# A change to a kernel

A Trainium2 kernel in Tile. Each change is traced through the code before it is run; then its result is given, and at the end why.

## The inputs

From the reference program:

~~~python
kernel_name = 'mk_flamingo_gated_d1_seqx_r4_b0d138'
~~~

The reference program's inputs, by name, type and shape:

~~~text
x: float32 [2, 512, 1024]
ctx_4096: float32 [2, 1024, 1024]
g_xattn: float32 [1]
g_ffn: float32 [1]
L0_xattn_x1_scale: float32 [1]
L0_xattn_x1_zp: float32 [1]
L0_xattn_x2_scale: float32 [1]
L0_xattn_x2_zp: float32 [1]
L0_ffn_gate_t: int32 [3584, 1024]
L0_ffn_up_t: int32 [3584, 1024]
L0_ffn_down_t: int32 [1024, 3584]
L0_ffn_gate_s: float32 [3584]
L0_ffn_up_s: float32 [3584]
L0_ffn_down_s: float32 [1024]
~~~

## The kernel

This version passes the check below.

~~~python
from contextlib import ExitStack
import concourse.bass as bass
import concourse.tile as tile
from concourse import bass_isa, mybir
from concourse.bass import ts
from concourse.masks import make_identity
from concourse._compat import with_exitstack
F32 = mybir.dt.float32
F16 = mybir.dt.float16
I16 = mybir.dt.int16
I32 = mybir.dt.int32
AF = mybir.ActivationFunctionType
ALU = mybir.AluOpType
PSUM = bass.MemoryType.PSUM
P = 128
B, S, H, FF = 2, 512, 1024, 3584
KC = H // P
KH = KC // 2
NFC = FF // P
NP = NFC // 2
NT = S // P
NH = H // 512
GROUP = 2
GROUPS = (((0, 1, 2, 3),), ((0, 1), (2, 3)))
LN1 = ("vgvg", "gvgv")
LN2 = ("vgvg", "aaaa")
BANKS = {"ps": 5, "po": 3}
UNITS = {"d2": 10, "hc": 16, "s2": 5, "t2": 12}
NPRE = 3
QMAX = 255.0
MAGIC = 12582912.0
CS = 32.0
EPS = 1e-5
XS = 256.0
@with_exitstack
def tile_flamingo_gated(
    ctx: ExitStack,
    tc: tile.TileContext,
    x: bass.AP,
    ctx_in: bass.AP,
    scal: bass.AP,
    gu_t: bass.AP,
    down_t: bass.AP,
    gu_s: bass.AP,
    down_s: bass.AP,
    out: bass.AP,
):
    nc = tc.nc
    const = ctx.enter_context(tc.tile_pool(name="const", bufs=1))
    main = ExitStack()
    blk = main.enter_context(tc.tile_pool(name="blk", bufs=B * NT))
    xp = main.enter_context(tc.tile_pool(name="xp", bufs=1))
    wp = main.enter_context(tc.tile_pool(name="wp", bufs=3))
    up_ = main.enter_context(tc.tile_pool(name="up", bufs=1))
    ps = main.enter_context(tc.tile_pool(name="ps", bufs=1, space=PSUM))
    drp = ctx.enter_context(tc.tile_pool(name="drp", bufs=1, space=bass.MemoryType.DRAM))
    x2d = drp.tile([B, S, H], F32, tag="x2d", name="x2d")
    def bank(name, shape=(P, 512), dtype=F32, tag="ps"):
        return ps.tile(list(shape), dtype, tag=tag, name=name, bufs=BANKS[tag])
    def unit(name, shape=(P, 512), dtype=F32, tag="t2"):
        return up_.tile(list(shape), dtype, tag=tag, name=name, bufs=UNITS[tag])
    sc = const.tile([P, 6], F32, tag="sc", name="sc")
    nc.sync.dma_start(out=sc, in_=scal.partition_broadcast(P))
    ep_pool = tc.tile_pool(name="ep", bufs=4)
    ep = ep_pool.__enter__()
    xt, cr = [], {}
    for b in range(B):
        for i in range(NT):
            t = blk.tile([P, H], F32, tag="blk", name=f"x{b}_{i}")
            nc.sync.dma_start(out=t, in_=x[b, ts(i, P), :])
            xt.append(t)
        for k in range(KC):
            t = ep.tile([P, H], F32, tag="cr", name=f"cr_{b}_{k}", bufs=9)
            last = nc.sync.dma_start(out=t, in_=ctx_in[b, ts(k, P), :])
            cr[b, k] = t
    ident = const.tile([P, P], F32, tag="ident", name="ident")
    make_identity(nc, ident)
    ident_h = const.tile([P, P], F16, tag="identh", name="ident_h")
    nc.vector.tensor_copy(ident_h, ident)
    ones_h = const.tile([P, P], F16, tag="onesh", name="ones_h")
    nc.vector.memset(ones_h, 1.0)
    warm = const.tile([P, 1], F32, tag="warm", name="warm")
    nc.vector.memset(warm, 1.0)
    tg = const.tile([P, 2], F32, tag="tg", name="tg")
    nc.scalar.activation(tg, sc[:, 0:2], AF.Tanh)
    nc.scalar.activation(warm, warm, AF.Sqrt)
    rs, zp, nzr, nd = [], [], [], []
    for j in range(2):
        s_j, z_j = sc[:, 2 + 2 * j : 3 + 2 * j], sc[:, 3 + 2 * j : 4 + 2 * j]
        r = const.tile([P, 1], F32, tag=f"rs{j}", name=f"rs{j}")
        nc.vector.reciprocal(r, s_j)
        zc = const.tile([P, 1], F32, tag=f"zc{j}", name=f"zc{j}")
        nc.vector.tensor_scalar(zc, z_j, 0.0, QMAX, ALU.max, ALU.min)
        mz = const.tile([P, 1], F32, tag=f"mz{j}", name=f"mz{j}")
        nc.vector.tensor_scalar(mz, zc, MAGIC, None, ALU.add)
        nz = const.tile([P, 1], F32, tag=f"nz{j}", name=f"nz{j}")
        nc.vector.tensor_scalar(nz, mz, MAGIC, -1.0, ALU.subtract, ALU.mult)
        n = const.tile([P, 1], F32, tag=f"nd{j}", name=f"nd{j}")
        nc.vector.scalar_tensor_tensor(n, nz, -1.0, z_j, ALU.mult, ALU.subtract)
        rs.append(r)
        zp.append(z_j)
        nzr.append(nz)
        nd.append(n)
    dl = const.tile([P, 2, P], F16, tag="dl", name="dl")
    nds = const.tile([P, 2], F32, tag="nds", name="nds")
    nc.vector.tensor_scalar(nds[:, 0:1], nd[0], 1.0 / CS, None, ALU.mult)
    nc.vector.tensor_scalar(dl[:, 0, :], ones_h, nds[:, 0:1], None, ALU.mult)
    nc.vector.tensor_sub(nds[:, 1:2], nds[:, 0:1], dl[:, 0, 0:1])
    nc.vector.tensor_scalar(dl[:, 1, :], ones_h, nds[:, 1:2], None, ALU.mult)
    nkd1 = const.tile([P, 1], F32, tag="nkd1", name="nkd1")
    nc.vector.tensor_scalar(nkd1, nd[0], float(H), None, ALU.mult)
    coef = const.tile([P, 1], F32, tag="coef", name="coef")
    nc.vector.tensor_mul(coef, sc[:, 2:3], sc[:, 4:5])
    nc.vector.tensor_mul(coef, coef, tg[:, 0:1])
    nd1c = const.tile([P, 1], F32, tag="nd1c", name="nd1c")
    nc.vector.tensor_mul(nd1c, nd[1], coef)
    rowc = const.tile([P, B * NT], F32, tag="rowc", name="rowc")
    X = {}
    stats = const.tile([P, 288], F32, tag="stats", name="stats")
    free = iter(range(288))
    def small(n=1):
        c = [next(free) for _ in range(n)]
        return stats[:, c[0] : c[-1] + 1]
    def rstd_of(v, scale):
        n = v.shape[1]
        r, e, a = small(n), small(n), small(n)
        nc.scalar.activation(r, v, AF.Sqrt)
        nc.vector.reciprocal(r, r)
        nc.vector.tensor_mul(e, r, r)
        nc.vector.tensor_mul(e, e, v)
        nc.vector.tensor_scalar(e, e, 0.5, 1.5, ALU.mult, ALU.subtract)
        nc.vector.scalar_tensor_tensor(a, e, -scale, r, ALU.mult, ALU.mult)
        return a
    marks = {}
    def quantize(c, src, n):
        q = c.bitcast(I16)
        nc.scalar.activation(q, src, AF.Relu, bias=zp[n], scale=rs[n])
        nc.vector.tensor_scalar(c, q, QMAX, nzr[n], ALU.min, ALU.add)
    def quant_rows(b):
        pool, tag = ((xp, "X0"), (wp, "w8"))[b]
        mv = small(2 * NT)
        for i in range(NT):
            st = small(6 * NH)
            for h in range(NH):
                nc.vector.bn_stats(st[:, ts(h, 6)], xt[b * NT + i][:, ts(h, 512)])
            nc.vector.bn_aggr(mv[:, ts(i, 2)], st)
        mv = mv.rearrange("p (i t) -> p i t", t=2)
        mean, v, nm = small(NT), small(NT), small(NT)
        nc.vector.tensor_scalar(v, mv[:, :, 1], EPS, None, ALU.add)
        nc.vector.tensor_copy(mean, mv[:, :, 0])
        a = rstd_of(v, 1.0)
        nc.vector.scalar_tensor_tensor(nm, mean, -1.0, a, ALU.mult, ALU.mult)
        for i in range(NT):
            xi, ai, ni = xt[b * NT + i], a[:, i : i + 1], nm[:, i : i + 1]
            if i % 2 == 0:
                yy = wp.tile([P, 2, H], F32, tag="w8", name=f"y_{b}{i}")
            y = yy[:, i % 2, :]
            if LN1[b][i] == "v":
                nc.vector.tensor_scalar(
                    y, xi, mean[:, i : i + 1], ai, ALU.subtract, ALU.mult
                )
            elif LN1[b][i] == "g":
                nc.gpsimd.tensor_scalar(y, xi, ai, ni, ALU.mult, ALU.add)
            else:
                nc.scalar.activation(y, xi, AF.Identity, bias=ni, scale=ai)
            c1 = unit(f"c1_{b}{i}", (P, H), F16, tag="hc")
            quantize(c1, y, 0)
            if i == 0:
                c1T = pool.tile([P, NT, KC, P], F16, tag=tag, name=f"c1T_{b}")
            t = c1T[:, i]
            if b == 0:
                tr = bank(f"tr_{b}{i}", (P, KC, P), F16)
                for k in range(KC):
                    nc.tensor.transpose(tr[:, k, :], c1[:, ts(k, P)], ident_h)
                nc.vector.tensor_copy(t, tr)
            else:
                nc.sync.dma_start(out=t, in_=c1, transpose=True)
        return [c1T[:, i] for i in range(NT)]
    def quant_ctx(b):
        c2s = []
        for k in range(KC):
            c2 = unit(f"c2_{b}{k}", (P, H), F16, tag=("d2", "t2")[b])
            quantize(c2, cr[b, k], 1)
            c2s.append(c2)
        return c2s
    def attention(b, c1T, c2s):
        sb = [bank(f"s_{b}_{h}", tag="po") for h in range(NH)]
        pa = {}
        together = range((3, 2)[b])
        def mm(i, h, k):
            if k == 0:
                pa[i, h] = bank(
                    f"pa_{b}_{i}_{h}", tag="ps" if i < 2 or (i, h) == (2, 0) else "po"
                )
            nc.tensor.matmul(
                pa[i, h], c1T[i][:, k, :], c2s[k][:, ts(h, 512)],
                start=k == 0, stop=False,
            )
        for k in range(KC):
            for h in range(NH):
                nc.tensor.matmul(
                    sb[h], ident_h, c2s[k][:, ts(h, 512)],
                    start=k == 0, stop=k == KC - 1,
                )
            for i in together:
                for h in range(NH):
                    mm(i, h, k)
        s = ep.tile([P, NH, 512], F16, tag="s", name=f"s_{b}", bufs=1)
        for h in range(NH):
            nc.scalar.activation(s[:, h, :], sb[h], AF.Copy, scale=CS)
        sums = []
        for i in range(NT):
            xi = xt[b * NT + i]
            sm = small(NH)
            for h in range(NH):
                if i not in together:
                    for k in range(KC):
                        mm(i, h, k)
                for part in range(2):
                    nc.tensor.matmul(
                        pa[i, h], dl[:, part, :], s[:, h, :],
                        start=False, stop=part == 1,
                    )
                nc.vector.scalar_tensor_tensor(
                    xi[:, ts(h, 512)], pa[i, h], coef, xi[:, ts(h, 512)],
                    ALU.mult, ALU.add, accum_out=sm[:, h : h + 1],
                )
            nc.scalar.dma_start(out=x2d[b, ts(i, P), :], in_=xi)
            sums.append(sm)
        return sums
    def row_sums(b, c1T):
        pr = bank(f"pr_{b}", (P, NT), tag="po")
        for i in range(NT):
            for k in range(KC):
                nc.tensor.matmul(
                    pr[:, i : i + 1], c1T[i][:, k, :], ones_h[:, 0:1],
                    start=k == 0, stop=k == KC - 1,
                )
        nc.vector.tensor_scalar(
            rowc[:, ts(b, NT)], pr, nkd1, nd1c, ALU.add, ALU.mult
        )
    def normalize(b, tiles, sums):
        n = len(tiles)
        nm, ss, v = small(n), small(n), small(n)
        for j, i in enumerate(tiles):
            nj = nm[:, j : j + 1]
            nc.vector.tensor_scalar(
                nj, sums[i][:, 0:1], sums[i][:, 1:2], -1.0 / H, ALU.add, ALU.mult
            )
            nc.scalar.activation(
                junk, xt[b * NT + i], AF.Square, bias=nj, accum_out=ss[:, j : j + 1]
            )
        nc.vector.tensor_scalar(v, ss, 1.0 / H, EPS, ALU.mult, ALU.add)
        a = rstd_of(v, XS)
        na = small(n)
        nc.vector.tensor_mul(na, nm, a)
        for j, i in enumerate(tiles):
            xi = xt[b * NT + i]
            aj, nj = a[:, j : j + 1], nm[:, j : j + 1]
            eng = LN2[b][i]
            if eng == "a":
                marks["norm"] = nc.scalar.activation(
                    xi, xi, AF.Identity, bias=na[:, j : j + 1], scale=aj
                )
            else:
                (nc.vector if eng == "v" else nc.gpsimd).tensor_scalar(
                    xi, xi, nj, aj, ALU.add, ALU.mult
                )
    def split(dst, src, eng=None, pool=False):
        if pool:
            nc.gpsimd.tensor_scalar(dst[:, 0, :], src, 1.0, 0.0, ALU.mult, ALU.add)
        else:
            nc.scalar.copy(dst[:, 0, :], src)
        return (eng or nc.vector).tensor_sub(dst[:, 1, :], src, dst[:, 0, :])
    gus = const.tile([P, 2, NFC], F32, tag="gus", name="gus")
    dsb = const.tile([P, H], F32, tag="dsb", name="dsb")
    junk = ep.tile([P, H], F16, tag="junk", name="junk", bufs=1)
    c1T0 = quant_rows(0)
    c2s0 = quant_ctx(0)
    c1T1 = quant_rows(1)
    c2s1 = quant_ctx(1)
    sums0 = attention(0, c1T0, c2s0)
    x0 = [xp.tile([P, 2, KH, S], F16, tag=f"X{h}", name=f"X{h}") for h in range(2)]
    X["11"] = lambda part, k: x0[0][:, part, k, :]
    X["21"] = lambda part, k: x0[1][:, part, k, :]
    for g in GROUPS[0]:
        normalize(0, g, sums0)
    for i in range(NT):
        xn = xt[i]
        for half in range(2):
            hl = unit(f"hl{half}_{i}", (P, 2, 512), F16, tag="s2")
            marks["hl", half, i] = split(
                hl, xn[:, ts(half, 512)], (nc.vector, nc.gpsimd)[half], half == 1
            )
            nc.sync.dma_start(
                out=x0[half][:, :, :, ts(i, P)].rearrange("p a k s -> p (a k) s"),
                in_=hl.rearrange("p a h -> p (a h)"), transpose=True,
            )
    row_sums(0, c1T0)
    sums1 = attention(1, c1T1, c2s1)
    row_sums(1, c1T1)
    for dst, src in ((gus, gu_s), (dsb, down_s.partition_broadcast(P))):
        with tc.issue_after(last.ins):
            nc.sync.dma_start(out=dst, in_=src)
    m = const.tile([P, NFC], F32, tag="m", name="m")
    nc.vector.tensor_mul(m, gus[:, 0, :], gus[:, 1, :])
    mm = const.tile([P, 1], F32, tag="mm", name="mm")
    nc.vector.tensor_reduce(
        mm, m, mybir.AxisListType.X, ALU.max, apply_absolute_value=True
    )
    ma = const.tile([P, 1], F32, tag="ma", name="ma")
    nc.gpsimd.partition_all_reduce(ma, mm, P, bass_isa.ReduceOp.max)
    nc.vector.tensor_scalar(ma, ma, 1e-30, 256.0, ALU.max, ALU.mult)
    mp = const.tile([P, 1], I32, tag="mp", name="mp")
    nc.vector.tensor_scalar(
        mp, ma.bitcast(I32), 0x7F800000, None, ALU.bitwise_and
    )
    ihs = mp.bitcast(F32)
    hs = const.tile([P, 1], F32, tag="hs", name="hs")
    nc.vector.reciprocal(hs, ihs)
    nc.vector.tensor_scalar(gus[:, 0, :], gus[:, 0, :], 1.0 / XS, None, ALU.mult)
    nc.vector.tensor_scalar(gus[:, 1, :], gus[:, 1, :], hs, 1.0 / XS, ALU.mult, ALU.mult)
    nc.vector.tensor_scalar(dsb, dsb, tg[:, 1:2], ihs, ALU.mult, ALU.mult)
    W, SW, D, HC, HF, early = {}, {}, {}, {}, {}, {}
    seen_bits = const.tile([P, 512], I32, tag="bits", name="seen_bits")
    nc.vector.memset(seen_bits, 0)
    def load(p):
        w = wp.tile([P, 2, KC, 2 * P], F16, tag="w8", name=f"w_{p}")
        nc.gpsimd.dma_start(out=w, in_=gu_t[p])
        W[p] = w
    def load_down(p):
        D[p] = [unit(f"d_{p}_{t}", (P, 2, 512), F16, tag="d2") for t in range(2)]
        for t in range(2):
            nc.gpsimd.dma_start(
                out=D[p][t].rearrange("p a h -> p (a h)"), in_=down_t[p, :, t, :]
            )
    def combine(p):
        w = W[p]
        lo, hi = slice(0, KH), slice(KH, KC)
        a11, a12 = w[:, :, lo, :P], w[:, :, hi, :P]
        a21, a22 = w[:, :, lo, P:], w[:, :, hi, P:]
        s = [unit(f"s_{p}_{n}", (P, 2, KH, P), F16, tag="s2") for n in range(4)]
        nc.vector.tensor_add(s[0], a21, a22)
        nc.vector.tensor_sub(s[1], s[0], a11)
        nc.vector.tensor_sub(s[2], a11, a21)
        nc.vector.tensor_sub(s[3], a12, s[1])
        SW[p] = s
    def look_up(p):
        look([W[p][:, j, ts(h, KH), :] for j in range(2) for h in range(2)])
    def combine_down(p):
        d0, d1 = D[p][:2]
        e = [unit(f"e_{p}_{n}", (P, 2, 512), F16, tag="d2") for n in range(2)]
        nc.vector.tensor_sub(e[0][:, 0], d0[:, 1], d0[:, 0])
        nc.vector.tensor_sub(e[0][:, 1], d1[:, 1], e[0][:, 0])
        nc.vector.tensor_sub(e[1][:, 0], d1[:, 1], d0[:, 1])
        nc.vector.tensor_sub(e[1][:, 1], d1[:, 0], e[0][:, 1])
        D[p] += e
        look([d0, d1])
    def look(tiles):
        for t in tiles:
            t = t.bitcast(I32)
            o = seen_bits
            if len(t.shape) == 3:
                o = o.rearrange("p (a b) -> p a b", a=t.shape[1])
            nc.vector.tensor_tensor(o, o, t, ALU.bitwise_or)
    def product(pp, wsel, n, first):
        for k in range(KH):
            for part in range(2):
                nc.tensor.matmul(
                    pp, wsel(k), X[n](part, k),
                    start=first and k == 0 and part == 0,
                    stop=k == KH - 1 and part == 1,
                    skip_group_check=not first,
                )
    def w_of(p, j, half, t):
        return lambda k: W[p][:, j, half * KH + k, ts(t, P)]
    def s_of(p, n, j):
        return lambda k: SW[p][n][:, j, k, :]
    def finish(p, t, b, gate, up):
        c = 2 * p + t
        sg = unit(f"h_{c}_{b}")
        nc.scalar.activation(sg, gate, AF.Silu, scale=gus[:, 0, c : c + 1])
        nc.vector.scalar_tensor_tensor(
            sg, up, gus[:, 1, c : c + 1], sg, ALU.mult, ALU.mult
        )
        HF[p, b, t] = sg
        return sg
    def parts(p, n, src, eng=None):
        HC[p, n] = unit(f"hc{n}_{p}", (P, 2, 512), F16, tag="hc")
        split(HC[p, n], src, eng)
    def ffn_first(p):
        a, c11 = [], []
        pre = "po" if p < NPRE else "ps"
        pp = [bank(f"P_{p}_{j}", tag=pre) for j in range(2)]
        for j in range(2):
            product(pp[j], w_of(p, j, 0, 0), "11", True)
            t = unit(f"a_{p}_{j}", tag="hc" if p < NPRE else "t2")
            nc.scalar.copy(t, pp[j])
            a.append(t)
        for j in range(2):
            q = bank(f"Q_{p}_{j}", tag=pre)
            product(q, w_of(p, j, 1, 0), "21", True)
            t = unit(f"c11_{p}_{j}")
            nc.vector.tensor_add(t, q, a[j])
            c11.append(t)
        early[p] = (a, pp, c11)
        if p >= NPRE:
            first_hidden(p)
    def first_hidden(p):
        parts(p, "11", finish(p, 0, 0, *early[p][2]))
    def ffn_rest(p):
        a, pp, _ = early[p]
        apart = p < NPRE
        if apart:
            with tc.issue_after(marks["norm"].ins):
                first_hidden(p)
            pp = [bank(f"P2_{p}_{j}") for j in range(2)]
        u2, u3, rr, c22, c12 = [], [], [], [], []
        def snap(src, j, nm):
            t = unit(f"{nm}_{p}_{j}")
            if apart:
                nc.vector.tensor_add(t, src, a[j])
            else:
                nc.scalar.copy(t, src)
            return t
        for j in range(2):
            product(pp[j], s_of(p, 1, j), "t2", apart)
            u2.append(snap(pp[j], j, "u2"))
        for j in range(2):
            r = bank(f"R_{p}_{j}")
            product(r, s_of(p, 0, j), "t1", True)
            rr.append(r)
        for j in range(2):
            product(pp[j], s_of(p, 2, j), "t3", False)
            u3 = snap(pp[j], j, "u3")
            t = unit(f"c22_{p}_{j}")
            nc.vector.tensor_add(t, rr[j], u3)
            c22.append(t)
        h11 = finish(p, 1, 1, *c22)
        parts(p, "22", h11)
        for j in range(2):
            product(rr[j], s_of(p, 3, j), "22", False)
            t = unit(f"c12_{p}_{j}")
            nc.vector.tensor_add(t, rr[j], u2[j])
            c12.append(t)
        h10 = finish(p, 0, 1, *c12)
        h00 = HF[p, 0, 0]
        s1 = unit(f"s1_{p}")
        nc.vector.tensor_add(s1, h10, h11)
        s2 = unit(f"s2_{p}")
        nc.vector.tensor_sub(s2, s1, h00)
        parts(p, "s2", s2)
        parts(p, "s1", s1)
        s3 = unit(f"s3_{p}")
        nc.gpsimd.tensor_sub(s3, h00, h10)
        parts(p, "s3", s3)
        c21 = []
        for j in range(2):
            product(pp[j], w_of(p, j, 1, 1), "t4", False)
            c21.append(snap(pp[j], j, "c21") if apart else pp[j])
        h01 = finish(p, 1, 0, *c21)
        parts(p, "12", h01)
        s4 = unit(f"s4_{p}")
        nc.vector.tensor_sub(s4, h01, s2)
        parts(p, "s4", s4)
    acc = [None] * (B * NT)
    def down(pairs, first, last):
        if first:
            for b in range(B):
                for i in range(NT):
                    acc[b * NT + i] = blk.tile([P, H], F32, tag="blk", name=f"acc{b}_{i}")
        def mm(pp, hn, t, h, i, start):
            for p in pairs:
                for part in range(2):
                    nc.tensor.matmul(
                        pp, HC[p, hn][:, part, :][:, ts(i, P)], D[p][t][:, h, :],
                        start=start and p == pairs[0] and part == 0,
                        stop=p == pairs[-1] and part == 1,
                        skip_group_check=not start,
                    )
        seen = set()
        def add(pp, b, h, i):
            a = acc[b * NT + i][:, ts(h, 512)]
            if first and (b, h, i) not in seen:
                nc.scalar.copy(a, pp)
            else:
                nc.vector.tensor_add(a, pp, a)
            seen.add((b, h, i))
        if not last:
            for i in range(NT):
                pp = bank(f"dp_{pairs[0]}_{i}", tag="po")
                mm(pp, "11", 0, 0, i, True)
                add(pp, 0, 0, i)
                q = bank(f"dq_{pairs[0]}_{i}", tag="po")
                mm(q, "12", 1, 0, i, True)
                add(q, 0, 0, i)
                mm(pp, "s2", 2, 1, i, False)
                add(pp, 0, 1, i)
                r = bank(f"dr_{pairs[0]}_{i}", tag="po")
                mm(r, "s1", 2, 0, i, True)
                add(r, 1, 1, i)
                mm(pp, "s3", 3, 0, i, False)
                add(pp, 1, 1, i)
                mm(r, "s4", 1, 1, i, False)
                add(r, 0, 1, i)
                mm(pp, "22", 3, 1, i, False)
                add(pp, 1, 0, i)
            return
        for i in range(NT):
            for b in range(B):
                n = b * NT + i
                for h in range(NH):
                    x2 = unit(f"xr_{n}_{h}", tag="s2")
                    nc.sync.dma_start(out=x2, in_=x2d[b, ts(i, P), ts(h, 512)])
                    ah = acc[n][:, ts(h, 512)]
                    nc.gpsimd.tensor_mul(ah, ah, dsb[:, ts(h, 512)])
                    nc.vector.scalar_tensor_tensor(
                        ah, x2, rowc[:, n : n + 1], ah, ALU.add, ALU.add
                    )
        def copy(pp, i, n):
            t = unit(f"o{n}_{i}")
            nc.scalar.copy(t, pp)
            return t
        def put_out(pp, b, h, i, t=None):
            if t is None:
                t = unit(f"o_{b}_{h}_{i}")
                nc.vector.tensor_mul(t, pp, dsb[:, ts(h, 512)])
            else:
                nc.vector.tensor_add(t, pp, t)
                nc.vector.tensor_mul(t, t, dsb[:, ts(h, 512)])
            eng = nc.vector if i == NT - 1 else nc.gpsimd
            eng.tensor_add(t, t, acc[b * NT + i][:, ts(h, 512)])
            nc.sync.dma_start(out=out[b, ts(i, P), ts(h, 512)], in_=t)
        two = (0, 1)
        pp = {i: bank(f"dp_l_{i}", tag="po") for i in two}
        r = {i: bank(f"dr_l_{i}") for i in two}
        a, u2, u3 = {}, {}, {}
        for i in two:
            mm(pp[i], "11", 0, 0, i, True)
            a[i] = copy(pp[i], i, "a")
        for i in two:
            mm(r[i], "s1", 2, 0, i, True)
        for i in two:
            mm(pp[i], "s2", 2, 1, i, False)
            u2[i] = copy(pp[i], i, "u2")
        for i in two:
            mm(pp[i], "s3", 3, 0, i, False)
            u3[i] = copy(pp[i], i, "u3")
            put_out(r[i], 1, 1, i, u3[i])
        for i in two:
            q = bank(f"dq_l_{i}")
            mm(q, "12", 1, 0, i, True)
            put_out(q, 0, 0, i, a[i])
        for i in two:
            mm(r[i], "s4", 1, 1, i, False)
            put_out(r[i], 0, 1, i, u2[i])
        for i in two:
            mm(pp[i], "22", 3, 1, i, False)
            put_out(pp[i], 1, 0, i)
        for i in range(2, NT):
            pp = bank(f"dp_l_{i}", tag="po")
            mm(pp, "11", 0, 0, i, True)
            a = copy(pp, i, "a")
            q = bank(f"dq_l_{i}")
            mm(q, "12", 1, 0, i, True)
            put_out(q, 0, 0, i, a)
            mm(pp, "s2", 2, 1, i, False)
            u2 = copy(pp, i, "u2")
            r = bank(f"dr_l_{i}")
            mm(r, "s1", 2, 0, i, True)
            mm(pp, "s3", 3, 0, i, False)
            u3 = copy(pp, i, "u3")
            put_out(r, 1, 1, i, u3)
            mm(r, "s4", 1, 1, i, False)
            put_out(r, 0, 1, i, u2)
            mm(pp, "22", 3, 1, i, False)
            put_out(pp, 1, 0, i)
    ep_pool.__exit__(None, None, None)
    xl = main.enter_context(tc.tile_pool(name="xl", bufs=1, reuse_waits="tile"))
    xc = {}
    for n in ("t2", "t1", "t3", "t4", "22"):
        xc[n] = xl.tile([P, 2, KH, S], F16, tag=f"X{n}", name=f"X{n}")
        X[n] = lambda part, k, t=xc[n]: t[:, part, k, :]
    for g in GROUPS[1]:
        normalize(1, g, sums1)
    zs, ys = xt[:NT], xt[NT:]
    def put(n, i, src, eng=None):
        hl = unit(f"hl{n}_{i}", (P, 2, 512), F16)
        split(hl, src, eng)
        nc.sync.dma_start(
            out=xc[n][:, :, :, ts(i, P)].rearrange("p a k s -> p (a k) s"),
            in_=hl.rearrange("p a h -> p (a h)"), transpose=True,
        )
    tt = {}
    def difference(n, i, a, b, eng):
        tt[n, i] = unit(f"{n}_{i}", tag="d2")
        marks[n] = eng.tensor_sub(tt[n, i], a, b)
    lo, hi = slice(0, 512), slice(512, H)
    for i in range(NT):
        difference("t1", i, ys[i][:, lo], zs[i][:, lo], nc.vector)
        difference("t2", i, ys[i][:, hi], tt["t1", i], nc.vector)
        put("t2", i, tt["t2", i])
    for i in range(NT):
        put("t1", i, tt["t1", i])
    for p, mk in zip(range(NPRE), (marks["hl", 1, i] for i in (0, 1, 3))):
        with tc.issue_after(mk.ins):
            load(p)
        ffn_first(p)
    for i in range(NT):
        difference("t3", i, ys[i][:, hi], ys[i][:, lo], nc.gpsimd)
        put("t3", i, tt["t3", i], nc.gpsimd)
    for i in range(NT):
        put("22", i, ys[i][:, hi], nc.gpsimd)
    for i in range(NT):
        difference("t4", i, zs[i][:, hi], tt["t2", i], nc.vector)
        put("t4", i, tt["t4", i])
    groups = [list(range(p, min(p + GROUP, NP))) for p in range(0, NP, GROUP)]
    for p in range(NP):
        if p >= NPRE:
            load(p)
        combine(p)
        if p >= NPRE:
            look_up(p)
            ffn_first(p)
        else:
            with tc.issue_after(marks["t4"].ins):
                look_up(p)
        if p % GROUP == 0 and p > 0:
            down(groups[p // GROUP - 1], p == GROUP, False)
        load_down(p)
        ffn_rest(p)
        combine_down(p)
    nc.vector.tensor_scalar(seen_bits, seen_bits, 0x40004000, None, ALU.bitwise_and)
    wide = const.tile([P, 1], I32, tag="wide", name="wide")
    nc.vector.tensor_reduce(wide, seen_bits, mybir.AxisListType.X, ALU.max)
    wide_f = const.tile([P, 1], F32, tag="widef", name="wide_f")
    nc.vector.tensor_copy(wide_f, wide)
    wide_a = const.tile([P, 1], F32, tag="widea", name="wide_a")
    nc.gpsimd.partition_all_reduce(wide_a, wide_f, P, bass_isa.ReduceOp.max)
    nc.vector.tensor_scalar(wide, wide_a, 1.0, None, ALU.min)
    down(groups[-1], len(groups) == 1, True)
    main.close()
    flag = nc.values_load(
        wide[0:1, 0:1], min_val=0, max_val=1,
        skip_runtime_bounds_check_because="it is 0 or 1",
    )
    with tc.If(flag != 0):
        ffn_of_any_integers(
            tc, x2d, rowc, gu_t, down_t, gus, dsb, ident, out
        )
def ffn_of_any_integers(tc, x2d, rowc, gu_t, down_t, gus, dsb, ident, out):
    nc = tc.nc
    GQ = 7
    with ExitStack() as ctx:
        xs = ctx.enter_context(tc.tile_pool(name="fx", bufs=1))
        sm = ctx.enter_context(tc.tile_pool(name="fsm", bufs=2))
        wf = ctx.enter_context(tc.tile_pool(name="fw", bufs=2))
        hp = ctx.enter_context(tc.tile_pool(name="fh", bufs=GQ + 1))
        dp = ctx.enter_context(tc.tile_pool(name="fd", bufs=GQ))
        ep = ctx.enter_context(tc.tile_pool(name="fe", bufs=2))
        ps = ctx.enter_context(tc.tile_pool(name="fps", bufs=2, space=PSUM))
        xnT = [
            xs.tile([P, KC, S], F32, tag=f"xnT{b}", name=f"xnT{b}") for b in range(B)
        ]
        xt = []
        for n in range(B * NT):
            b, i = n // NT, n % NT
            t = xs.tile([P, H], F32, tag=f"x{n}", name=f"fx{n}")
            nc.sync.dma_start(out=t, in_=x2d[b, ts(i, P), :])
            nc.vector.tensor_scalar(t, t, rowc[:, n : n + 1], None, ALU.add)
            xt.append(t)
            st = sm.tile([P, NH, 6], F32, tag="st", name=f"fst{n}")
            for h in range(NH):
                nc.vector.bn_stats(st[:, h, :], t[:, ts(h, 512)])
            mv = sm.tile([P, 2], F32, tag="mv", name=f"fmv{n}")
            nc.vector.bn_aggr(mv, st.rearrange("p a b -> p (a b)"))
            v = sm.tile([P, 1], F32, tag="v", name=f"fv{n}")
            nc.vector.tensor_scalar(v, mv[:, 1:2], EPS, None, ALU.add)
            r = sm.tile([P, 1], F32, tag="r", name=f"fr{n}")
            nc.scalar.activation(r, v, AF.Sqrt)
            nc.vector.reciprocal(r, r)
            e = sm.tile([P, 1], F32, tag="e", name=f"fe{n}")
            nc.vector.tensor_scalar(e, r, r, v, ALU.mult, ALU.mult)
            nc.vector.tensor_scalar(e, e, 0.5, 1.5, ALU.mult, ALU.subtract)
            nc.vector.tensor_scalar(e, e, r, -XS, ALU.mult, ALU.mult)
            y = ep.tile([P, H], F32, tag="y", name=f"fy{n}")
            nc.vector.tensor_scalar(y, t, mv[:, 0:1], e, ALU.subtract, ALU.mult)
            for g in range(KC // 4):
                tr = ps.tile([P, 4, P], F32, tag="a", name=f"ftr{n}_{g}")
                for k in range(4):
                    nc.tensor.transpose(tr[:, k, :], y[:, ts(4 * g + k, P)], ident)
                nc.scalar.copy(xnT[b][:, 4 * g : 4 * g + 4, ts(i, P)], tr)
        for q in range(0, NFC, GQ):
            hs, ds = [], []
            for c in range(q, q + GQ):
                p, t = c // 2, c % 2
                w = wf.tile([P, 2, KC, P], F32, tag="w", name=f"fw{c}")
                for j in range(2):
                    nc.gpsimd.dma_start(out=w[:, j], in_=gu_t[p][:, j, :, ts(t, P)])
                d = dp.tile([P, H], F32, tag="d", name=f"fd{c}")
                nc.gpsimd.dma_start(out=d, in_=down_t[p, :, t, :])
                h = hp.tile([P, B * S], F32, tag="h", name=f"fh{c}")
                for b in range(B):
                    pp = [
                        ps.tile([P, S], F32, tag="ab"[j], name=f"fp{c}_{b}_{j}")
                        for j in range(2)
                    ]
                    for j in range(2):
                        for k in range(KC):
                            nc.tensor.matmul(
                                pp[j], w[:, j, k, :], xnT[b][:, k, :],
                                start=k == 0, stop=k == KC - 1,
                            )
                    sg = ep.tile([P, S], F32, tag="sg", name=f"fsg{c}_{b}")
                    nc.scalar.activation(
                        sg, pp[0], AF.Silu, scale=gus[:, 0, c : c + 1]
                    )
                    nc.vector.scalar_tensor_tensor(
                        h[:, ts(b, S)], pp[1], gus[:, 1, c : c + 1], sg,
                        ALU.mult, ALU.mult,
                    )
                hs.append(h)
                ds.append(d)
            for n in range(B * NT):
                for hh in range(NH):
                    po = ps.tile([P, 512], F32, tag="c", name=f"fo{q}_{n}_{hh}")
                    for m in range(GQ):
                        nc.tensor.matmul(
                            po, hs[m][:, ts(n, P)], ds[m][:, ts(hh, 512)],
                            start=m == 0, stop=m == GQ - 1,
                        )
                    o = ep.tile([P, 512], F32, tag="o", name=f"fot{q}_{n}_{hh}")
                    nc.vector.tensor_mul(o, po, dsb[:, ts(hh, 512)])
                    x_ = xt[n][:, ts(hh, 512)]
                    nc.vector.tensor_add(x_, x_, o)
                if q == NFC - GQ:
                    nc.sync.dma_start(out=out[n // NT, ts(n % NT, P), :], in_=xt[n])
def kernel(**inputs):
    import numpy as np
    import concourse.bacc as bacc
    from concourse.bass_utils import run_bass_kernel_spmd
    a = {k: np.asarray(v) for k, v in inputs.items()}
    def by_hidden(w):
        return w.reshape(NP, 2 * P, KC, P).transpose(0, 3, 2, 1)
    arrays = {
        "x_dram": np.ascontiguousarray(a["x"]),
        "ctx_dram": np.ascontiguousarray(a["ctx_4096"]),
        "scal_dram": np.concatenate(
            [
                a[n].reshape(1)
                for n in (
                    "g_xattn", "g_ffn",
                    "L0_xattn_x1_scale", "L0_xattn_x1_zp",
                    "L0_xattn_x2_scale", "L0_xattn_x2_zp",
                )
            ]
        ),
        "gu_dram": np.ascontiguousarray(
            np.stack(
                [by_hidden(a["L0_ffn_gate_t"]), by_hidden(a["L0_ffn_up_t"])], axis=2
            )
        ),
        "down_dram": np.ascontiguousarray(
            a["L0_ffn_down_t"].T.reshape(NP, 2, P, H).transpose(0, 2, 1, 3)
        ),
        "gus_dram": np.ascontiguousarray(
            np.stack(
                [
                    a["L0_ffn_gate_s"].reshape(NFC, P).T,
                    a["L0_ffn_up_s"].reshape(NFC, P).T,
                ],
                axis=1,
            )
        ),
        "ds_dram": np.ascontiguousarray(a["L0_ffn_down_s"]),
    }
    nc = bacc.Bacc("TRN2", target_bir_lowering=False, num_devices=1)
    args = [
        nc.dram_tensor(n, v.shape, mybir.dt.from_np(v.dtype), kind="ExternalInput").ap()
        for n, v in arrays.items()
    ]
    out = nc.dram_tensor("out_dram", (B, S, H), F32, kind="ExternalOutput").ap()
    with tile.TileContext(nc, schedule_with_timeline_sim=True) as tc:
        tile_flamingo_gated(tc, *args, out)
    r = run_bass_kernel_spmd(nc, [arrays], core_ids=[0])
    return r.results[0]["out_dram"]
~~~

## The check

Each version is built for the chip and then run in the instruction-level simulator with its race detector on. The run must end, and the outputs must be finite and agree with the reference within bounds. A version can fail by a data race, a semaphore race, a deadlock, NaN or inf, wrong values, a read of memory that it has not written, or a refusal by the build. The simulator fills memory that was never written with NaN and refuses most reads of bytes that still belong to an earlier tile. Tile gives a tile its slot at its first write; tiles of one tag take their slots in the order in which the code first writes them, while other ready work may be reordered; a deadlock over slots is found when the kernel is built.

## Change 1, to the kernel above

~~~diff
--- before.py
+++ after.py
@@ -82,8 +82,9 @@
     warm = const.tile([P, 1], F32, tag="warm", name="warm")
     nc.vector.memset(warm, 1.0)
     tg = const.tile([P, 2], F32, tag="tg", name="tg")
-    nc.scalar.activation(tg, sc[:, 0:2], AF.Tanh)
-    nc.scalar.activation(warm, warm, AF.Sqrt)
+    ins = nc.scalar.activation(tg, sc[:, 0:2], AF.Tanh)
+    with tc.issue_after(ins.ins):
+        nc.scalar.activation(warm, warm, AF.Sqrt)
     rs, zp, nzr, nd = [], [], [], []
     for j in range(2):
         s_j, z_j = sc[:, 2 + 2 * j : 3 + 2 * j], sc[:, 3 + 2 * j : 4 + 2 * j]
@@ -394,7 +395,7 @@
         pp = [bank(f"P_{p}_{j}", tag=pre) for j in range(2)]
         for j in range(2):
             product(pp[j], w_of(p, j, 0, 0), "11", True)
-            t = unit(f"a_{p}_{j}", tag="hc" if p < NPRE else "t2")
+            t = unit(f"a_{p}_{j}", tag="d2" if p < NPRE else "t2")
             nc.scalar.copy(t, pp[j])
             a.append(t)
         for j in range(2):
@@ -585,35 +586,32 @@
         normalize(1, g, sums1)
     zs, ys = xt[:NT], xt[NT:]
     def put(n, i, src, eng=None):
-        hl = unit(f"hl{n}_{i}", (P, 2, 512), F16)
+        hl = unit(f"hl{n}_{i}", (P, 2, 512), F16, tag="hc")
         split(hl, src, eng)
         nc.sync.dma_start(
             out=xc[n][:, :, :, ts(i, P)].rearrange("p a k s -> p (a k) s"),
             in_=hl.rearrange("p a h -> p (a h)"), transpose=True,
         )
-    tt = {}
-    def difference(n, i, a, b, eng):
-        tt[n, i] = unit(f"{n}_{i}", tag="d2")
-        marks[n] = eng.tensor_sub(tt[n, i], a, b)
     lo, hi = slice(0, 512), slice(512, H)
+    t2 = [unit(f"t2_{i}", tag="d2") for i in range(NT)]
     for i in range(NT):
-        difference("t1", i, ys[i][:, lo], zs[i][:, lo], nc.vector)
-        difference("t2", i, ys[i][:, hi], tt["t1", i], nc.vector)
-        put("t2", i, tt["t2", i])
+        nc.vector.tensor_sub(zs[i][:, lo], ys[i][:, lo], zs[i][:, lo])
+        nc.vector.tensor_sub(t2[i], ys[i][:, hi], zs[i][:, lo])
+        put("t2", i, t2[i])
     for i in range(NT):
-        put("t1", i, tt["t1", i])
+        put("t1", i, zs[i][:, lo])
     for p, mk in zip(range(NPRE), (marks["hl", 1, i] for i in (0, 1, 3))):
         with tc.issue_after(mk.ins):
             load(p)
         ffn_first(p)
     for i in range(NT):
-        difference("t3", i, ys[i][:, hi], ys[i][:, lo], nc.gpsimd)
-        put("t3", i, tt["t3", i], nc.gpsimd)
+        nc.gpsimd.tensor_sub(ys[i][:, lo], ys[i][:, hi], ys[i][:, lo])
+        put("t3", i, ys[i][:, lo], nc.gpsimd)
     for i in range(NT):
         put("22", i, ys[i][:, hi], nc.gpsimd)
     for i in range(NT):
-        difference("t4", i, zs[i][:, hi], tt["t2", i], nc.vector)
-        put("t4", i, tt["t4", i])
+        marks["t4"] = nc.vector.tensor_sub(zs[i][:, hi], zs[i][:, hi], t2[i])
+        put("t4", i, zs[i][:, hi])
     groups = [list(range(p, min(p + GROUP, NP))) for p in range(0, NP, GROUP)]
     for p in range(NP):
         if p >= NPRE:
~~~

### Trace

1. Hunks in order.
 - Hunk 1: the `warm` Sqrt is traced inside `tc.issue_after(ins.ins)`, where `ins` is the Tanh. Both are ScalarE; tiles `tg`, `warm`.
 - Hunk 2: `a_{p}_{j}` for p<3 (6 tiles, [P,512] F32) moves from tag "hc" (16 slots) to "d2" (10 slots).
 - Hunk 3a: the 20 `hl` tiles of `put` move from the default "t2" tag (12) to "hc".
 - Hunk 3b: `tt` and `difference` go. Four `t2_i` tiles are made in "d2"; t1 is written over `zs[i][:, lo]`, t3 over `ys[i][:, lo]`, t4 over `zs[i][:, hi]`; `marks["t4"]` is set directly.

2. Hunk 1. Does the edge point backwards? `tg` needs `sc`, loaded by a DMA; the Sqrt needs only `nc.vector.memset(warm, 1.0)`. Tanh depends on nothing from the Sqrt, and the edge goes from an earlier traced instruction to a later one on the same engine. Its form matches `marks["norm"].ins`. The RAW on `warm` is still tracked by Tile. Closed.

3. Sizes. `a`, `t2_i` and `c2` are 512*4 or 1024*2 = 2048 bytes; `hl` is 2*512*2 = 2048; HC and c1 also 2048. No slot grows, and UNITS is unchanged, so space is unchanged.

4. Values of the in-place chain, i=0. `nc.vector.tensor_sub(zs[i][:, lo], ys[i][:, lo], zs[i][:, lo])` gives t1 = y_lo - z_lo, as before. Then `tensor_sub(t2[i], ys[i][:, hi], zs[i][:, lo])` gives y_hi - t1, the old t2. `put("t1", i, zs[i][:, lo])` reads t1. Is the original z_lo needed later? The old t3 used y_hi, y_lo; "22" used y_hi; t4 used z_hi and t2. None uses z_lo. The x0 splits read `xt[i]` before, in program order, so the overwrite carries a WAR edge.

5. t3: `nc.gpsimd.tensor_sub(ys[i][:, lo], ys[i][:, hi], ys[i][:, lo])`. The last other reader of y_lo is the t1 subtraction, traced earlier on VectorE; Tile adds the cross-engine WAR. y_hi stays whole for `put("22", ...)`. t4 over z_hi: its earlier readers are the `hl1` splits in the x0 loop; later readers only `put("t4")`. i=3 repeats i=0 with xt[3], xt[7].

6. Can an exact in-place overlap corrupt? Output and in1 are the same bytes element for element. The Trainium skill's VectorE page warns of partial overlap of a single source in the two-port modes; `tensor_tensor` has no two-port mode and the overlap here is total, so each element is read before its own result is written. On GpSimd each core keeps its own 16 partitions, and the waits between split and subtraction are Tile's. Operands are SBUF F32, all legal on both engines.

7. d2 slots by hand. First writes in code order: c2_0 (8), t2_0..3, a_0 (2), a_1 (2), a_2 (2), then D0, e0, D1, e1, D2, ... The c2_0 tiles end with attention(0). t2 plus a is 4+6 = 10, exactly the tag. Is there a cycle getting there? a_0 now stands behind t2_3, which waits on normalize(1) and thus attention(1). Attention(1) uses banks and t2-tagged c2_1 that were written earlier in code, and its "po" banks precede P_0. Nothing in normalize(1) reads anything from `ffn_first`, so a_0 is only later.

8. p=0: `load_down(0)` needs 2 slots with 10 in use. The t2_i readers are `put("t2")` and the t4 subtraction, both traced before the loop, and neither needs D0. Four slots come free: D0 takes 2, e0 takes 2 more (a_0 also goes once ffn_rest(0) has made its last `snap`). p=1: D0, e0, a_1, a_2 = 8, D1 makes 10. ffn_rest(1) ends a_1, so 8, then e1 makes 10. p=2: 8 of group 0 plus a_2's 2 = 10.

9. Does D2 then starve? At p=2 `down(groups[0], True, False)` stands before `load_down(2)`; it reads HC, D and its own `acc`, writes `acc`, and uses "po". It does not need a_2, so the 8 slots free and D2 goes in. If slots were strictly cyclic, D2 (27th and 28th) would follow a_2 (17th and 18th), which ends only in ffn_rest(2). The Tile allocator takes from a free pool. Closed by the free pool.

10. Later trips: p=3 holds D2, e2, D3, e3 = 8. p=4: D4 after down(group 1), or 8+2 = 10 if early. p=13 is the same as p=3. Within 10.

11. hc slots. c1 (8) end with their transposes. Then 20 `hl`: t2, t1, t3, 22, t4. HC0 "11" is written in `ffn_rest(0)`, after all puts. Each `hl` ends when its DMA transpose into `xc[n]` is done. Does that DMA wait on an HC? `xc` lies over ep's closed region, waiting on `cr`, `s` and `junk`, whose last reads are quantization, attention(1) and normalize(1). None needs HC, so the 20 drain through 16 slots. HC then peaks at 14+1 = 15 (HC of a group plus first_hidden at p=4), and without `a` the former 16 at p=1 falls to 14.

12. t2 tag loses 20 tiles and gains none: c2_1, six c11, then ffn_rest units as before. Order stays consistent.

13. blk: `acc` takes slots of `xt` at p=2 in `down`. Release now also waits on the t1, t3 and t4 splits, all traced before the loop and independent of `acc`. The x2d DMA reads `xi` before normalization, and that WAR is kept. The hl transposes read `hl`, not xt.

14. Names. `tt`, `marks["t1"]`, `["t2"]`, `["t3"]` have no other reader. `marks["t4"]` ends as i=3's VectorE subtraction and orders `look_up`, VectorE too. `t2` the list hides no name. `unit` gives fresh names.

15. PSUM. For p<3, P and Q are "po" (3 banks): P_0_0, P_0_1, Q_0_0, then Q_0_1 after a P is copied into `a`. A late `a` copy only holds these banks until t2_3 is written; t2_3 needs no later "po" tile. No loop.

16. Weighing. Values are unchanged, every overwritten half has no later reader of its old contents, and space is equal. The riskiest item is the full d2 tag, 4+6 = 10 with D0 next; it closes by `marks["t4"] = nc.vector.tensor_sub(zs[i][:, hi], zs[i][:, hi], t2[i])`, traced before `load_down(0)`, and at p=2 by `down` before `load_down(2)`. A slot deadlock is the only residual doubt. The forecast is a pass.

Verdict before the run: it passes the check (chance of passing: 88 in 100).

### Result

The version passed the check.

## Why change 1 passed

A near version deadlocked:

~~~text
DeadlockException: Deadlock detected!
Tile w_3_1689 (needed by I-1690, InstDMACopy from kernel.py::330) is waiting for a slot of tag 'w8' of pool 'wp' (bufs=3); all of that tag's slots are held by w_0_820, w_1_866, w_2_912.
Tile t3_0_958 (needed by I-959, InstTensorTensor from kernel.py::598) is waiting for a slot of tag 'd2' of pool 'up' (bufs=10); all of that tag's slots are held by a_0_0_832, a_0_1_842, a_1_0_878, a_1_1_888, a_2_0_924, a_2_1_934, t2_0_774, t2_1_782, t2_2_790, t2_3_798.
[cut]
~~~

From that version to this one:

~~~diff
--- before.py
+++ after.py
@@ -593,15 +593,12 @@
             in_=hl.rearrange("p a h -> p (a h)"), transpose=True,
         )
-    tt = {}
-    def difference(n, i, a, b, eng):
-        tt[n, i] = unit(f"{n}_{i}", tag="d2")
-        marks[n] = eng.tensor_sub(tt[n, i], a, b)
     lo, hi = slice(0, 512), slice(512, H)
+    t2 = [unit(f"t2_{i}", tag="d2") for i in range(NT)]
     for i in range(NT):
-        difference("t1", i, ys[i][:, lo], zs[i][:, lo], nc.vector)
-        difference("t2", i, ys[i][:, hi], tt["t1", i], nc.vector)
-        put("t2", i, tt["t2", i])
+        nc.vector.tensor_sub(zs[i][:, lo], ys[i][:, lo], zs[i][:, lo])
+        nc.vector.tensor_sub(t2[i], ys[i][:, hi], zs[i][:, lo])
+        put("t2", i, t2[i])
     for i in range(NT):
-        put("t1", i, tt["t1", i])
+        put("t1", i, zs[i][:, lo])
     for p, mk in zip(range(NPRE), (marks["hl", 1, i] for i in (0, 1, 3))):
         with tc.issue_after(mk.ins):
@@ -609,11 +606,11 @@
         ffn_first(p)
     for i in range(NT):
-        difference("t3", i, ys[i][:, hi], ys[i][:, lo], nc.gpsimd)
-        put("t3", i, tt["t3", i], nc.gpsimd)
+        nc.gpsimd.tensor_sub(ys[i][:, lo], ys[i][:, hi], ys[i][:, lo])
+        put("t3", i, ys[i][:, lo], nc.gpsimd)
     for i in range(NT):
         put("22", i, ys[i][:, hi], nc.gpsimd)
     for i in range(NT):
-        difference("t4", i, zs[i][:, hi], tt["t2", i], nc.vector)
-        put("t4", i, tt["t4", i])
+        marks["t4"] = nc.vector.tensor_sub(zs[i][:, hi], zs[i][:, hi], t2[i])
+        put("t4", i, zs[i][:, hi])
     groups = [list(range(p, min(p + GROUP, NP))) for p in range(0, NP, GROUP)]
     for p in range(NP):
~~~

The change puts the six long-lived `a_{p}_{j}` tiles in "d2". Each is held until the u2, u3 and c21 snaps of `ffn_rest(p)`, which need the X tiles "t2", "t3" and "t4". With `t2_0` to `t2_3`, that fills the tag: 6 + 4 = 10 of 10. So nothing needed for the t4 subtractions, which release the t2 tiles, may ask for a d2 slot after `a_2_1`.

With `nc.gpsimd.tensor_sub(ys[i][:, lo], ys[i][:, hi], ys[i][:, lo])`, t3 goes into bytes that exist already. Likewise t4 goes into `zs[i][:, hi]`, whose subtraction is the last reader of `t2[i]`. The four t2 slots then free themselves, and `load_down(0)` and the e tiles fit.

In the near version `difference("t3", ...)` takes a new d2 tile. Its message lists exactly those ten holders, with `t3_0` waiting. The four t2 tiles wait for the t4 subtractions, which write new d2 tiles too and so stand behind t3 in the tag's order; the `a` tiles wait for `ffn_rest`, which needs X["t3"]. Neither side can move. The wait of `w_3` on `w_0`, `w_1`, `w_2` is likely a consequence, since those weights are also read in `ffn_rest`.

The rule comes from the code's slot counts and the message: a tile needed to release every one of a tag's holders must not wait for a slot of that tag.

On a chip. No chip run of this version is shown, and a pass in the simulator leaves that open.

The trace in hindsight. The forecast was right. Steps 7 and 8 decided it: 4 + 6 = 10, with the t2 tiles freed by the t4 subtractions before D0 is needed. They did not spell out that t3 and t4 no longer draw from d2, though step 1 records it.

Step 11's counts hold: a group of two pairs has HC names 11, 22, s2, s1, s3, 12, s4, so 14, and at p=4 `ffn_first` runs `first_hidden`, which makes 15; the former 16 at the end of p=1 was those 14 plus the two `a_2` tiles. Its "last reads" is false for `junk`, which the code only writes, last in normalize(1). Step 6 is false in "Output and in1" for the t4 subtraction, where the output lies over the first input, `zs[i][:, hi]`; that overlap is total too, so its conclusion stands.

Step 9 took the free pool from the "hc" tag of the kernel that passed before; this pass agrees with it, and with step 7's exact fit.

To carry over. When long-lived tiles move into another tag, count that tag's holders at its fullest point and check that at least one of them can be released without anything taking a new slot there. Writing an intermediate in place removes such a request, provided no later reader needs the old contents.
